# A change to a kernel

A Trainium2 kernel in raw Bass. Each change is traced through the code before it is run; then its result is given, and at the end why.

## The inputs

From the reference program:

~~~python
kernel_name = 'mk_conv_seq_d2_conv_nchw128_3ca195'
~~~

The reference program's inputs, by name, type and shape:

~~~text
x: float32 [32, 128, 56, 56]
L0_conv_dw_kernel: float32 [128, 1, 7, 7]
L0_conv_dw_bias: float32 [128]
L0_conv_ln_gamma: float32 [128]
L0_conv_ln_beta: float32 [128]
L0_conv_Wg: float32 [128, 8]
L0_conv_bg: float32 [8]
L0_conv_W1: float32 [8, 128, 512]
L0_conv_b1: float32 [8, 512]
L0_conv_W2: float32 [8, 512, 128]
L0_conv_b2: float32 [8, 128]
L0_conv_layer_scale: float32 [128, 1, 1]
L1_conv_w1: float32 [8, 128]
L1_conv_b1: float32 [8]
L1_conv_g1: float32 [8]
L1_conv_be1: float32 [8]
L1_conv_m1: float32 [8]
L1_conv_v1: float32 [8]
L1_conv_wh: float32 [128, 8]
L1_conv_bh: float32 [128]
L1_conv_ww: float32 [128, 8]
L1_conv_bw: float32 [128]
L1_conv_wc: float32 [128, 128, 3, 3]
L1_conv_bc: float32 [128]
L1_conv_g2: float32 [128]
L1_conv_be2: float32 [128]
L1_conv_m2: float32 [128]
L1_conv_v2: float32 [128]
~~~

## The kernel

This version passes the check below. Parts that the changes do not touch are left out, as marked.

~~~python
# ... lines 1 to 5 stand in the diff
BF16 = mybir.dt.bfloat16
U32 = mybir.dt.uint32
I32 = mybir.dt.int32
U16 = mybir.dt.uint16
ALU = mybir.AluOpType
ACT = mybir.ActivationFunctionType
AX_X = mybir.AxisListType.X
C = 128
# ... lines 14 to 19 left out
E = 8
NH = 4
KT = 49
CHK = 7
NCHK = KT // CHK
BLOCKS = 4
# ... lines 26 to 32 stand in the diff
POSITIONS_USED = 130
FIRST_BLOCK = 1 + CLASSES
LEAST_BLOCKS = FIRST_BLOCK + 784
ROWS = 128 * (LEAST_BLOCKS + CLASSES)
FIRST_PART = 13
def plan(n_images):
# ... lines 39 to 43 left out
    return dict(N=n_images, T=tokens, CAP=cap, PR=pairs, J=pairs * KT, LAST=blocks - (TILES - 1) * BLOCKS)
class Steps:
    def __init__(self, eng, sem, per_round):
        self.eng, self.sem, self.per_round, self.base, self.k = eng, sem, per_round, 0, 0
# ... lines 48 to 50 left out
    def done(self, ins):
        self.k += 1
        ins.then_inc(self.sem, 1)
        self.eng.wait_ge(self.sem, self.base + self.k)
def column(v):
    return v.rearrange("(c o) -> c o", o=1)
def row(v, partitions):
    return v.rearrange("(a c) -> a c", a=1).to_broadcast([partitions, v.shape[0]])
def set_identity(pool, ident, sem):
    pool.memset(ident, 0.0).then_inc(sem, 1)
    pool.wait_ge(sem, 1)
    pool.affine_select(out=ident, in_=ident, compare_op=ALU.not_equal, fill=1.0, base=0,
                       pattern=[[-1, 128]], channel_multiplier=1).then_inc(sem, 1)
def conv_norm_phase(nc, s, x, dw_kernel, dw_bias, bands, conv, xn, ln_gamma, ln_beta, Wg, bg, logits):
    N, PR = s["N"], s["PR"]
# ... lines 66 to 85 left out
    with ExitStack() as ctx:
        sb = lambda name, shape, dt=F32: ctx.enter_context(nc.sbuf_tensor(name, shape, dt))
        sem = lambda name: ctx.enter_context(nc.semaphore(name))
# ... lines 89 to 110 left out
        taps_in, bias_in, vec_in = sem("taps_in"), sem("bias_in"), sem("vec_in")
        band_set, band_out, margins_set = sem("band_set"), sem("band_out"), sem("margins_set")
        ident_set, ones_set, turner_set, sums_done, shift_set = map(
            sem, ("ident_set", "ones_set", "turner_set", "sums_done_n", "shift_set"))
# ... lines 115 to 133 left out
        def half_stored(eng, hf):
            for b in range(RB):
                eng.wait_ge(rows_out[b], 32 * (NPAIR // RB) * (hf + 1))
        @block.sync
        def _(sp):
            sp.dma_start(taps[:], dw_kernel.rearrange("c o kh kw -> c (o kh kw)").rearrange("c (kh kw) -> c kh kw", kh=KS)).then_inc(taps_in, 16)
            sp.dma_start(bias_all[:], row(dw_bias, 128)).then_inc(bias_in, 16)
# ... lines 141 to 201 left out
        def _(pool):
            pool.memset(turner[:, 0:C], -1.0 / C).then_inc(ident_set, 1)
            pool.wait_ge(ident_set, 1)
            pool.affine_select(out=turner[:, 0:C], in_=turner[:, 0:C], compare_op=ALU.not_equal, fill=1.0 - 1.0 / C, base=0,
                               pattern=[[-1, C]], channel_multiplier=1).then_inc(ident_set, 1)
# ... lines 207 to 251 left out
        def _(act):
            act.wait_ge(margins_set, 1)
            act.wait_ge(bias_in, 16)
# ... lines 255 to 303 left out
        def _(pe):
# ... lines 305 to 336 left out
            pe.wait_ge(ident_set, 2)
# ... lines 338 to 343 left out
                        pe.wait_ge(rows_ready, NPAIR)
                    chunk(i - LAG)
# ... lines 346 to 353 stand in the diff
        self.xn, self.xy, self.slots = xn, xy, slots
        self.chunks = s["PR"] * NCHK
        self.chunk = [sb(f"chunk{i}", [128, CHK, C]) for i in range(self.STAGED)]
        self.twice = [sb(f"twice{i}", [128, CHK, 2, C]) for i in range(self.DOUBLED)]
        self.chunk_in = [sem(f"chunk_in{i}") for i in range(self.STAGED)]
        self.copied = sem("copied")
        self.scattered = [sem(f"scattered{i}") for i in range(self.DOUBLED)]
        self.chunks_scattered = sem("chunks_scattered")
    def load(self, pool, n):
        g, ch = divmod(n, NCHK)
        i = n % self.STAGED
        pool.dma_start(self.chunk[i][:].rearrange("p k c -> p (k c)"),
                       self.xn[g * 128:(g + 1) * 128, ch * CHK * C:(ch + 1) * CHK * C]).then_inc(self.chunk_in[i], 16)
    def landed(self, pool, n):
        turn, i = divmod(n, self.DOUBLED)
        pool.wait_ge(self.scattered[i], (turn + 1) * CHK * 16)
        pool.sem_inc(self.chunks_scattered, 1)
    def put(self, pool, n, limit):
        i, d = n % self.STAGED, n % self.DOUBLED
        pool.wait_ge(self.chunk_in[i], (n // self.STAGED + 1) * 16)
        if n >= self.DOUBLED:
            pool.wait_ge(self.scattered[d], (n // self.DOUBLED) * CHK * 16)
        pool.tensor_copy(self.twice[d][:], self.chunk[i][:].unsqueeze(2).to_broadcast([128, CHK, 2, C])).then_inc(self.copied, 1)
        pool.wait_ge(self.copied, n + 1)
        if n + self.STAGED < self.chunks:
            self.load(pool, n + self.STAGED)
        for j in range(CHK):
            at = j * self.chunks + n
            pool.indirect_dma_start(
                out=self.xy[:, :], out_offset=bass.IndirectOffsetOnAxis(ap=self.slots[:, at:at + 1], axis=0),
# ... lines 384 to 387 left out
class Picks:
    def __init__(self, nc, ctx, s, gates):
        sb = lambda name, shape, dt=F32: ctx.enter_context(nc.sbuf_tensor(name, shape, dt))
# ... lines 391 to 396 stand in the diff
        self.where = sb("where", [128, POSITIONS, 2, E], U32)
# ... lines 398 to 404 stand in the diff
    EV = EG // 2
# ... lines 406 to 409 left out
    RANK_GROUPS = [(c, min(c + 5, ALL)) for c in range(0, ALL, 5)]
# ... lines 411 to 415 left out
    EDGE = E * MARKS
    assert MARKS * STEP == GR
    with ExitStack() as ctx:
        sb = lambda name, shape, dt=F32: ctx.enter_context(nc.sbuf_tensor(name, shape, dt))
        sem = lambda name: ctx.enter_context(nc.semaphore(name))
        area = sb("area", [128, 3 * E * J])
        prio = area[:, 0:E * J].rearrange("p (e j) -> p e j", e=E)
        temp = area[:, E * J:2 * E * J]
        late = area[:, 2 * E * J:3 * E * J].bitcast(BF16)
        pick = [late[:, c * E * J:(c + 1) * E * J].rearrange("p (e j) -> p e j", e=E) for c in (1, 0)]
# ... lines 426 to 437 stand in the diff
        code, code0 = (t[:].rearrange("p (k g) -> p k g", k=CHK) for t in (picks.code, picks.code0))
        slots_k = slots[:].rearrange("p (k g) -> p k g", k=CHK)
# ... lines 440 to 451 stand in the diff
        zeros = sb("zeros", [128, 2 * C])
# ... lines 453 to 462 left out
        fresh, done_by, shift = (spent[:, i * E * EDGE:(i + 1) * E * EDGE].rearrange("p (e i) -> p e i", e=E) for i in range(3))
        free = area[:, ALL * J // 2:]
# ... lines 465 to 469 left out
        tails_u = sb("tails_u", [128, CLASSES], U32)
# ... lines 471 to 474 left out
        total = ctx.enter_context(nc.psum_tensor("total", [128, GROUPS, 512], F32))
        lower = ctx.enter_context(nc.psum_tensor("lower", [128, 2, 512], F32))
        sums = ctx.enter_context(nc.psum_tensor("sums", [128, 2, 512], F32))
        extra = ctx.enter_context(nc.psum_tensor("extra", [128, 2, 512], F32))
        sum_bank = [sums[:, 0, :], sums[:, 1, :], lower[:, 0, :], lower[:, 1, :]]
        early_bank = total[:, 1, :]
        low_bank = [total[:, 0, :], extra[:, 0, :], extra[:, 1, :], sums[:, 0, :], sums[:, 1, :], lower[:, 0, :], lower[:, 1, :]]
        mid_ready, signs_ready, count_ready, total_ready = (
            [sem(f"{n}{h}") for h in range(GROUPS)] for n in ("mid_ready", "signs_ready", "count_ready", "total_ready"))
        consts_set, ramps_set, dve_step, exp_ask, exp_done, above_counted, above_total, zeros_set = map(
            sem, ("consts_set", "ramps_set", "dve_step", "exp_ask", "exp_done", "above_counted", "above_total", "zeros_set"))
        pool_step = sem("pool_step")
        ties_set, ties_summed, flags_set, class_summed, sums_copied, class_lower, placed = map(
# ... lines 488 to 493 stand in the diff
        def by_token(t):
            return t.unsqueeze(1).to_broadcast([128, E, J])
        def group(t, h):
# ... lines 497 to 513 stand in the diff
            sp.wait_ge(zeroed, 48 + 16 * CLASSES)
        @block.gpsimd
        def _(pool):
# ... lines 517 to 522 stand in the diff
                pool.memset(enough[:, h * EG + EV:(h + 1) * EG], float(2 * CAP - 128 * J))
            pool.memset(cand[:], 0.5)
# ... lines 525 to 530 left out
            limit = pool.to_reg(ROWS - 1)
            for n in range(scatter.STAGED):
                scatter.load(pool, n)
# ... lines 534 to 558 left out
            pool.wait_ge(zeroed, 48 + 16 * CLASSES)
# ... lines 560 to 563 left out
        def _(act):
            act.wait_ge(exp_ask, 1)
            act.activation(top[1], top[1], ACT.Exp).then_inc(exp_done, 1)
            for r in range(SEARCH_STEPS):
                for h in range(GROUPS):
                    act.wait_ge(mid_ready[h], r + 1)
                    for i in range(EG - EV):
                        e = h * EG + EV + i
                        last = act.activation(junk[:, e, :], prio[:, e, :], ACT.Sign, bias=minus_mid[:, e:e + 1],
                                              accum_out=count[:, e:e + 1])
                    last.then_inc(signs_ready[h], 1)
            act.wait_ge(ramps_set, 1)
            for i, (c0, c1) in enumerate(SUM_GROUPS):
                act.wait_ge(class_summed, 1 + i)
                for c in range(c0, c1):
                    last = act.activation(run[:, c, 1:GR + 1], sum_bank[i % 4][:, (c - c0) * GR:(c - c0 + 1) * GR], ACT.Copy,
# ... lines 580 to 582 left out
            act.wait_ge(zeroed, 48)
            clear_tails(act, CLASSES // 2, CLASSES)
            act.wait_ge(table_set, 1)
            act.dma_start(tables.where[0:1, 0:128, :, :], where_rows[:, 0, :, :]).then_inc(table_out, 16)
            act.dma_start(tables.where[0:1, 128:POSITIONS, :, :], where_rows[0:REST, 1, :, :]).then_inc(table_out, 16)
            act.dma_start(chunks_row[0:1, 0:128, :], chunks_f[:, 0, :]).then_inc(table_out, 16)
            act.dma_start(chunks_row[0:1, 128:POSITIONS, :], chunks_f[0:REST, 1, :]).then_inc(table_out, 16)
# ... lines 590 to 595 stand in the diff
                    pe.wait_ge(count_ready[h], r + 1)
                    pe.wait_ge(signs_ready[h], r + 1)
                    pe.matmul(total[:, h, 0:EG], ones[:], group(count, h), start=True, stop=True).then_inc(total_ready[h], 1)
            pe.wait_ge(above_counted, 1)
            pe.matmul(total[:, 0, 0:E], ones[:], count[:], start=True, stop=True).then_inc(above_total, 1)
            pe.wait_ge(ramps_set, 1)
            pe.wait_ge(ties_set, 1)
            for out, by in ((sums, ones_b), (lower, below_b)):
                for h in range(2):
                    for k in range(CHK):
                        last = pe.matmul(out[:, h, 0:EG * GR], by[:], tie[:, h * EG:(h + 1) * EG, k, :],
                                         start=(k == 0), stop=(k == CHK - 1))
            last.then_inc(ties_summed, 1)
            for i, (c0, c1) in enumerate(SUM_GROUPS):
# ... lines 610 to 619 left out
            def class_ranks(i):
                c0, c1 = RANK_GROUPS[i]
# ... lines 622 to 633 left out
        def _(dve):
            own = Steps(dve, dve_step, 10 ** 6)
            do = own.done
            def fold(out, of, op, temp, n, parts=1):
# ... lines 638 to 641 left out
                do(last)
                do(dve.tensor_tensor(quarter, half[:, 0:2, :], half[:, 2:4, :], op))
# ... lines 644 to 667 stand in the diff
                        dve.wait_ge(total_ready[h], r)
                        do(dve.tensor_tensor(group(hit, h), total[:, h, 0:EG], group(enough, h), ALU.is_ge))
                        if r == 1:
                            do(dve.scalar_tensor_tensor(group(enough, h), group(hit, h), 4.0 * 128 * J, group(enough, h),
# ... lines 672 to 677 left out
                    for i in range(EV):
                        e = h * EG + i
                        last = dve.tensor_scalar(junk[:, e, :], prio[:, e, :], cand[:, e:e + 1], 0.0, ALU.is_ge, ALU.add,
                                                 accum_out=count[:, e:e + 1])
# ... lines 682 to 685 left out
            do(dve.scalar_tensor_tensor(bound[:], hit[:], 0.5 ** SEARCH_STEPS, low[:], ALU.mult, ALU.add))
            for e in range(E):
# ... lines 688 to 694 stand in the diff
            do(dve.memset(ahead[:, :, 0, :], 0.0))
            for e in range(E):
                last = dve.tensor_scalar(tie[:, e], prio_k[:, e], bound[:, e:e + 1], 2.0 ** e, ALU.is_equal, ALU.mult)
            last.then_inc(ties_set, 1)
            for e in range(E):
                last = dve.tensor_scalar(kept[:, e], prio_k[:, e], bound[:, e:e + 1], 2.0 ** e, ALU.is_gt, ALU.mult)
            do(last)
            dve.wait_ge(ties_set, 1)
            for k in range(1, CHK):
                do(dve.tensor_tensor(ahead[:, :, k], ahead[:, :, k - 1], tie[:, :, k - 1], ALU.add))
# ... lines 705 to 717 left out
            def bits(out, of, temp):
                do(dve.tensor_tensor(temp[:, 0:4], of[:, 0:4], of[:, 4:8], ALU.add))
                do(dve.tensor_tensor(temp[:, 4:6], temp[:, 0:2], temp[:, 2:4], ALU.add))
                do(dve.tensor_tensor(out, temp[:, 4], temp[:, 5], ALU.add))
# ... lines 722 to 727 left out
            def place_classes(bank, before, c0, c1, g0, g1):
                G = g1 - g0
                ranks = bank[:, 0:(c1 - c0) * G].rearrange("p (c g) -> p c g", g=G)
                do(dve.tensor_tensor(ranks, ranks, before, ALU.add))
                for c in range(c0, c1):
                    do(dve.copy_predicated(place[:, :, g0:g1], flags[:, c, :, g0:g1].bitcast(U16),
                                           ranks[:, c - c0, :].unsqueeze(1).to_broadcast([128, CHK, G])))
                dve.sem_inc(placed, 1)
            def rank_within(g0, g1):
                for d in range(1, CHK):
                    out = inner[:, 1:, g0:g1] if d == 1 else same[:, 0:CHK - d, g0:g1]
                    do(dve.tensor_tensor(out, code[:, d:, g0:g1], code[:, 0:CHK - d, g0:g1], ALU.is_equal))
# ... lines 740 to 742 left out
                do(dve.tensor_tensor(slots_k[:, :, g0:g1], place[:, :, g0:g1], inner[:, :, g0:g1], ALU.add))
            def whole_part(t):
# ... lines 745 to 752 stand in the diff
            do(dve.tensor_copy(block_in[:, 1:], blocks_c[:]))
            do(dve.tensor_tensor_scan(block_in[:], one_c[:], block_in[:], 0.0, ALU.mult, ALU.add))
# ... lines 755 to 760 left out
            dve.tensor_scalar(tails_u[0:1, :], tail_block[0:1, :], 128.0, None, ALU.mult).then_inc(tails_set, 1)
# ... lines 762 to 766 left out
            dve.wait_ge(class_lower, 1)
            place_classes(early_bank, early_run[:, :, 0:G0], 0, ALL, 0, G0)
# ... lines 769 to 774 stand in the diff
            whole_part(marks[:, :, 1:MARKS])
            do(dve.tensor_tensor(marks[:, :, MARKS], block_at, blocks_c[:], ALU.add))
# ... lines 777 to 783 left out
            do(dve.tensor_tensor(fresh, seen[:, :, E:], seen[:, :, 0:EDGE], ALU.subtract))
            do(dve.tensor_tensor_scan(flat(done_by), flat(edge_on[:]), flat(fresh), 0.0, ALU.mult, ALU.add))
# ... lines 786 to 788 left out
            do(dve.tensor_tensor(flat(fresh)[:, 0:last_i], flat(shift)[:, 1:], flat(shift)[:, 0:last_i], ALU.subtract))
            for h in range(2):
                do(dve.tensor_scalar(rank[:, h, :], done_by[:, :, EDGE - 1], rank_base[:, h:h + 1], None, ALU.add))
            for h in range(2):
                for e in range(E):
                    at = rank[:, h, e:e + 1]
# ... lines 795 to 800 left out
            do(dve.tensor_tensor(address[:], address[:], origin[:].unsqueeze(1).to_broadcast([128, 2, E]), ALU.add))
# ... lines 802 to 808 left out
            do(dve.tensor_tensor(used[:], used[:], dump[:].unsqueeze(1).to_broadcast([128, 2, E]), ALU.mult))
            dve.tensor_tensor(where_rows[:, :, 1, :], address[:], used[:], ALU.add).then_inc(table_set, 1)
            for i, (c0, c1) in enumerate(RANK_GROUPS):
                dve.wait_ge(class_lower, 2 + i)
                place_classes(low_bank[i % len(low_bank)], run[:, c0:c1, G0:GR], c0, c1, G0, GR)
            dve.wait_ge(placed, 1 + NRG)
            set_slots(G0, GR)
# ... lines 816 to 822 stand in the diff
    RING = E
    AHEAD = 5
    chunks_scattered = scatter.chunks_scattered
    with ExitStack() as ctx:
        sb = lambda name, shape, dt=F32: ctx.enter_context(nc.sbuf_tensor(name, shape, dt))
        sem = lambda name: ctx.enter_context(nc.semaphore(name))
        halves = xy.rearrange("r (h c) -> (r h) c", h=2)
# ... lines 830 to 840 stand in the diff
        hid = [sb(f"hid{h}", [128, NH, NT]) for h in range(2)]
        yt = [sb(f"yt{h}", [C, NT]) for h in range(2)]
        xt_ps = [ctx.enter_context(nc.psum_tensor(f"xt_ps{h}", [128, 512], F32)) for h in range(2)]
# ... lines 844 to 851 stand in the diff
        hid_done, hid_ready = sem("hid_done"), sem("hid_ready")
        y_done, yt_ready = sem("y_done"), sem("yt_ready")
        back_done, out_ready = sem("back_done"), sem("out_ready")
        block = ctx.enter_context(nc.Block())
        def rounds(eng, turn):
            for e in range(E):
                turn(e, e, 0, True, False, False)
            with eng.Fori(1, TILES - 2) as q:
# ... lines 860 to 863 left out
            for e in range(E):
# ... lines 865 to 885 stand in the diff
                return [sp.snap(r, donate=True, min_val=0, max_val=2 * ROWS - 256 + 1) for r in regs]
            def load(t, e, q, fresh, blocks):
                i = e % RING
                if not fresh:
                    sp.wait_ge(turned, t - RING + 1)
                at = addresses(q, e, 0, blocks)
                sp.wait_ge(chunks_scattered, sp.value_load(tables.chunks[0:1, bass.ds(q, 1), e:e + 1].rearrange("p q e -> p (q e)"),
                                                           min_val=1, max_val=PR * NCHK))
                for k in range(blocks):
                    sp.dma_start(rows_in[i][:, k, :], halves[bass.ds(at[k], 256), :].rearrange("(p h) c -> p h c", h=2)[:, 0, :]
                                 ).then_inc(tile_in[i], 16)
            def store(t, e, q, blocks):
                i = e % RING
                sp.wait_ge(out_ready, t + 1)
                at = addresses(q, e, 1, blocks)
                for k in range(blocks):
                    sp.dma_start(halves[bass.ds(at[k], 256), :].rearrange("(p h) c -> p h c", h=2)[:, 0, :], rows_out[i][:, k, :]
# ... lines 903 to 905 left out
            def turn(t, e, q, first, last, before_last):
                if not (last and e + AHEAD >= E):
                    wraps = e + AHEAD >= E
                    load(t + AHEAD, (e + AHEAD) % E, q + wraps, first and not wraps,
# ... lines 910 to 912 left out
            for i in range(RING):
# ... lines 914 to 930 stand in the diff
                    pe.wait_ge(xt_ready, t - 1)
                for k in range(blocks):
                    last = pe.transpose(xt_ps[e % 2][:, k * 128:(k + 1) * 128], rows_in[e][:, k, :], ident[:])
                last.then_inc(turned, 1)
            def up(t, e, fresh, cols):
                pe.wait_ge(xt_ready, t + 1)
                for f in range(NH):
                    if not fresh:
                        pe.wait_ge(hid_ready, t * NH + f - NH + 1)
# ... lines 940 to 946 stand in the diff
                    last = pe.matmul(y_ps[:, 0:cols], w2_sb[e][:, f, :], hid[e % 2][:, f, 0:cols],
                                     start=(f == 0), stop=(f == NH - 1))
                last.then_inc(y_done, 1)
            def columns_to_rows(t, e, fresh, blocks):
                pe.wait_ge(yt_ready, t + 1)
                if not fresh:
                    pe.wait_ge(out_ready, t)
                for k in range(blocks):
                    last = pe.transpose(back_ps[:, k, :], yt[e % 2][:, k * 128:(k + 1) * 128], ident[:])
                last.then_inc(back_done, 1)
            rows_to_columns(0, 0, 0, True, BLOCKS)
            def turn(t, e, q, first, last, before_last):
                blocks = LAST if last else BLOCKS
                wraps = e + 1 == E
                up(t, e, first and e == 0, blocks * 128)
                if not (last and wraps):
                    rows_to_columns(t + 1, (e + 1) % E, q + wraps, first and e == 0,
                                    LAST if last or before_last and wraps else BLOCKS)
                if not (first and e < 1):
                    down(t - 1, (e - 1) % E, first and e == 1, (blocks if e >= 1 else BLOCKS) * 128)
                if not (first and e < 2):
                    columns_to_rows(t - 2, (e - 2) % E, first and e == 2, blocks if e >= 2 else BLOCKS)
# ... lines 969 to 971 left out
            columns_to_rows(end - 2, E - 2, False, LAST)
# ... lines 973 to 979 stand in the diff
                    if f == 0 and not (first and e < 2):
                        act.wait_ge(y_done, t - 1)
                    act.wait_ge(hid_done, t * NH + f + 1)
                    act.activation(hid[e % 2][:, f, 0:cols], hid_ps[f][:, 0:cols], ACT.Gelu,
                                   bias=b1_cols[:, e * NH + f:e * NH + f + 1]).then_inc(hid_ready, 1)
# ... lines 985 to 997 stand in the diff
                    dve.wait_ge(hid_done, t * NH - NH)
                dve.tensor_copy(xt[e % 2][:, 0:cols], xt_ps[e % 2][:, 0:cols]).then_inc(xt_ready, 1)
            def scale(t, e, fresh, cols):
                dve.wait_ge(y_done, t + 1)
                if not fresh:
                    dve.wait_ge(back_done, t - 1)
                dve.tensor_scalar(yt[e % 2][:, 0:cols], y_ps[:, 0:cols], b2_cols[:, e:e + 1], scale_col[:, 0:1],
                                  ALU.add, ALU.mult).then_inc(yt_ready, 1)
            def result(t, e, q, fresh, blocks):
                dve.wait_ge(back_done, t + 1)
                if not fresh:
                    dve.wait_ge(tile_out[e], q * (16 * BLOCKS))
                dve.tensor_copy(rows_out[e][:, 0:blocks, :], back_ps[:, 0:blocks, :]).then_inc(out_ready, 1)
            def split_gates():
                own = Steps(dve, gate_step, 10 ** 6)
                do = own.done
                code, code0 = picks.code, picks.code0
# ... lines 1015 to 1042 left out
def output_phase(nc, s, x, xn, xy, ln_beta, slots, gates, logits, out, p):
    PR, N = s["PR"], s["N"]
# ... lines 1045 to 1056 left out
    with ExitStack() as ctx:
        sb = lambda name, shape, dt=F32: ctx.enter_context(nc.sbuf_tensor(name, shape, dt))
        sem = lambda name: ctx.enter_context(nc.semaphore(name))
        ident = sb("ident_o", [128, 128])
# ... lines 1061 to 1087 left out
        ident_set, const_in, eps_set, const_turned, const_copied, const_step, root_ask, root_done, const_ready, margins_set, zero_set = map(
# ... lines 1089 to 1096 left out
        dve_step = sem("dve_o_step")
# ... lines 1098 to 1110 left out
        def _(sp):
# ... lines 1112 to 1114 left out
            for group in (vec, small):
                for n, dst in group.items():
                    sp.dma_start(dst[:], column(p[n])).then_inc(const_in, 16)
            def load_z(g, ch, first):
                if not first:
                    sp.wait_ge(tp_done, (g - 1) * NCHK + ch + 1)
                sp.dma_start(z[ch], xn[bass.ds(g * 128, 128), ch * CC:(ch + 1) * CC]).then_inc(xn_in[ch], 16)
            def load_x(g, b):
                sp.dma_start(summed[b][:].rearrange("c (n q) -> c n q", n=2),
                             x_v[:, bass.ds(g * 2, 2), :]).then_inc(x_in[b], 16)
# ... lines 1125 to 1138 left out
        def _(pool):
# ... lines 1140 to 1144 left out
            def set_index(n, slot):
                pool.tensor_tensor(index[slot][:], slots[:].rearrange("p (k g) -> p k g", k=CHK)[:, :, n],
                                   zero[:].to_broadcast([128, CHK]), ALU.add).then_inc(index_set, 1)
# ... lines 1148 to 1170 left out
        def _(pe):
            pe.wait_ge(ident_set, 2)
            pe.wait_ge(const_in, 17 * 16)
            wc_v = wc_rows.rearrange("o (c t) -> o t c", t=9)
            for t in range(9):
                if t >= 1:
                    pe.wait_ge(const_copied, t)
                pe.transpose(cpre[:, 0:C], wc_v[:, t, :], ident[:]).then_inc(const_turned, 1)
# ... lines 1179 to 1181 left out
            pe.transpose(cpre[0:RED, 256:384], ww_rows[:], ident[:]).then_inc(const_turned, 1)
# ... lines 1183 to 1196 left out
            def body(g, b, first, last_pair, first_prev=False):
# ... lines 1198 to 1203 left out
                for ch in range(NCHK):
# ... lines 1205 to 1214 left out
                    if ch in LAST_CHUNK:
                        bank(img, i)
                        bank(img, i + 1)
                        at = g * 2 + img
                        pe.wait_ge(pooled_ready, at + 1)
                        pe.matmul(ap[0:RED, 0:A], w1_t[:], pooled[:], start=True, stop=True).then_inc(att1_done, 1)
                        bank(img, i + 2)
                        pe.wait_ge(att_ready, at + 1)
# ... lines 1223 to 1239 left out
        def _(act):
# ... lines 1241 to 1245 left out
            def conv_out(g, b, i, fresh):
# ... lines 1247 to 1254 left out
                act.dma_start(out_v[:, bass.ds(g * 2 + img, 1), hb * HB * W:(hb + 1) * HB * W],
                              outb[o][:].unsqueeze(1)).then_inc(out_done[o], 16)
            def weights(at):
                act.wait_ge(att2_done, at + 1)
# ... lines 1259 to 1286 left out
        def _(dve):
# ... lines 1288 to 1300 left out
            own = Steps(dve, const_step, 10 ** 6)
# ... lines 1302 to 1308 left out
            do(dve.tensor_tensor(shift1[:], small["b1"][:], small["m1"][:], ALU.subtract))
# ... lines 1310 to 1333 left out
            def attend(g, b, img, last):
                at = g * 2 + img
# ... lines 1336 to 1346 left out
                dve.wait_ge(att1_done, at + 1)
# ... lines 1348 to 1353 left out
                dve.wait_ge(weigh_ready, at + 1)
# ... lines 1355 to 1358 left out
                dve.wait_ge(half_scaled, at + 1)
# ... lines 1360 to 1369 left out
def build(nc, x, dw_kernel, dw_bias, ln_gamma, ln_beta, Wg, bg, W1, b1, W2, b2, layer_scale,
          w1, ab1, g1, be1, m1, v1, wh, bh, ww, bw, wc, bc, g2, be2, m2, v2, out):
    s = plan(x.shape[0])
    bands = nc.dram_tensor("bands", (C * KS, 2 * H), F32).ap()
    conv = nc.dram_tensor("conv", (2, C, H, s["N"] // 2 * W), F32).ap()
    xy = nc.dram_tensor("xy", (ROWS + 1, 2 * C), F32).ap()
    xn = nc.dram_tensor("xn", (s["PR"] * 128, KT * C), F32).ap()
    with ExitStack() as ctx:
        logits = ctx.enter_context(nc.sbuf_tensor("logits", [128, E, s["J"]], F32))
        conv_norm_phase(nc, s, x, dw_kernel, dw_bias, bands, conv, xn, ln_gamma, ln_beta, Wg, bg, logits)
# ... lines 1380 to 1389 stand in the diff
_INS = ["x"] + ["L0_conv_" + n for n in ("dw_kernel", "dw_bias", "ln_gamma", "ln_beta", "Wg", "bg", "W1", "b1", "W2", "b2", "layer_scale")] \
    + ["L1_conv_" + n for n in ("w1", "b1", "g1", "be1", "m1", "v1", "wh", "bh", "ww", "bw", "wc", "bc", "g2", "be2", "m2", "v2")]
def kernel(**inputs):
    import numpy as _np
    import concourse.bacc as _bacc
    from concourse import mybir as _mybir
    from concourse.bass_utils import run_bass_kernel_spmd as _run
    nc = _bacc.Bacc("TRN2", target_bir_lowering=False, num_devices=1)
    arrays, args = {}, []
    for name in _INS:
        a = _np.ascontiguousarray(inputs[name])
        arrays[f"in_{name}_dram"] = a
        args.append(nc.dram_tensor(f"in_{name}_dram", a.shape, _mybir.dt.from_np(a.dtype), kind="ExternalInput").ap())
    shape = inputs["x"].shape
    args.append(nc.dram_tensor("out_dram", shape, _mybir.dt.float32, kind="ExternalOutput").ap())
# ... lines 1405 to 1407 left out
~~~

## The check

Each version is built for the chip and then run in the instruction-level simulator with its race detector on. The run must end, and the outputs must be finite and agree with the reference within bounds. A version can fail by a data race, a semaphore race, a deadlock, NaN or inf, wrong values, a read of memory that it has not written, or a refusal by the build. The simulator fills memory that was never written with NaN and refuses most reads of bytes that still belong to an earlier tile. The race detector takes semaphore waits and drains, with what follows from them, as order. Queue order serves between TensorE's matmuls and transposes, except in the row-tile case below; on another engine it does not order a compute instruction's write after an earlier compute instruction's read, whatever the distance. It also counts as data races, when nothing orders them, two engines on one PSUM bank and 32-partition quadrant, reads included; two matmuls from different row tiles of one tiling mode into one bank and quadrant; and two Pool instructions in which different Q7 cores both read or both write the same 16 partitions, the cores being counted from each operand's start partition. A wait on an engine's compute instruction covers its earlier compute instructions. Most reads of SBUF or PSUM bytes last written under another tensor's name are refused, padding included.

## Change 1, to the kernel above

~~~diff
--- before.py
+++ after.py
@@ -1,5 +1,5 @@
 from contextlib import ExitStack
-from itertools import count
+import itertools
 import concourse.bass as bass
 from concourse import mybir
 F32 = mybir.dt.float32
@@ -26,7 +26,7 @@
 LN_EPS = 1e-6
 BN_EPS = 1e-5
 SEARCH_STEPS = 24
-EARLY = 8
+EARLY = 6
 CLASSES = E * (E + 1) // 2
 TILES = 33
 POSITIONS = TILES * BLOCKS
@@ -346,8 +346,8 @@
             for m in range(PER_HALF, CHUNKS):
                 chunk(m)
 class Scatter:
-    STAGED = 3
-    DOUBLED = 3
+    STAGED = 2
+    DOUBLED = 2
     def __init__(self, nc, ctx, s, xn, xy, slots):
         sb = lambda name, shape, dt=F32: ctx.enter_context(nc.sbuf_tensor(name, shape, dt))
         sem = lambda name: ctx.enter_context(nc.semaphore(name))
@@ -391,6 +391,13 @@
         J = s["J"]
         self.top = [gates[:, c, :] for c in range(2)]
         self.code, self.code0 = (sb(n, [128, J], BF16) for n in ("code", "code0"))
+class Experts:
+    def __init__(self, nc, ctx):
+        sb = lambda name, shape, dt=F32: ctx.enter_context(nc.sbuf_tensor(name, shape, dt))
+        self.w1_sb = [sb(f"w1_sb{e}", [C, NH * 128]) for e in range(E)]
+        self.b1_rows, self.b2_rows, self.scale_col = sb("b1_rows", [E * NH, 128]), sb("b2_rows", [E, C]), sb("scale_col", [C, 1])
+        self.b1_cols, self.b2_cols, self.beta_e = sb("b1_cols", [128, E * NH]), sb("b2_cols", [C, E]), sb("beta_e", [C, 1])
+        self.ident = sb("ident_e", [128, 128])
 class Tables:
     def __init__(self, nc, ctx, s):
         sb = lambda name, shape, dt: ctx.enter_context(nc.sbuf_tensor(name, shape, dt))
@@ -398,7 +405,7 @@
         self.chunks = sb("chunks_of_tile", [128, TILES, E], U32)
 def class_of(a, b):
     return a * E - a * (a - 1) // 2 + b - a
-def route_phase(nc, s, logits, xy, slots, picks, tables, scatter):
+def route_phase(nc, s, logits, xy, slots, picks, tables, experts, scatter, ln_beta, W1, b1, b2, layer_scale):
     PR, J, CAP = s["PR"], s["J"], s["CAP"]
     GROUPS = 2
     EG = E // GROUPS
@@ -426,12 +433,12 @@
         whole = area[:].bitcast(BF16)
         assert ALL * J <= 5 * E * J
         flags = whole[:, 0:ALL * J].rearrange("p (c k g) -> p c k g", c=ALL, k=CHK)
-        junk = sb("junk", [128, E, J], BF16)
         both = logits[:].rearrange("p e j -> p (e j)").bitcast(BF16)
         by_chunk = lambda t: t.rearrange("p e (k g) -> p e k g", k=CHK)
         tie = by_chunk(both[:, 0:E * J].rearrange("p (e j) -> p e j", e=E))
         kept = by_chunk(both[:, E * J:2 * E * J].rearrange("p (e j) -> p e j", e=E))
         temp_b = temp.bitcast(BF16)
+        junk = temp_b[:, 0:E * J].rearrange("p (e j) -> p e j", e=E)
         ahead = by_chunk(temp_b[:, 0:E * J].rearrange("p (e j) -> p e j", e=E))
         taken = by_chunk(temp_b[:, E * J:2 * E * J].rearrange("p (e j) -> p e j", e=E))
         top = picks.top
@@ -440,12 +447,15 @@
         first, rel = (sb(n, [128, J]) for n in ("first", "rel"))
         place = first[:].rearrange("p (k g) -> p k g", k=CHK)
         same, inner = (rel[:].bitcast(BF16)[:, i * J:(i + 1) * J].rearrange("p (k g) -> p k g", k=CHK) for i in range(2))
+        w1_sb, b1_rows, b2_rows, scale_col, b1_cols, b2_cols, beta_e, ident = (
+            experts.w1_sb, experts.b1_rows, experts.b2_rows, experts.scale_col, experts.b1_cols, experts.b2_cols, experts.beta_e,
+            experts.ident)
         ones, ones_b = sb("ones_r", [128, 128]), sb("ones_b", [128, 128], BF16)
         below_b = sb("below_b", [128, 128], BF16)
         bound, low, cand, count, hit, need, minus_mid, enough, weight = (
             sb(n, [128, E]) for n in ("bound", "low", "cand", "count", "hit", "need", "minus_mid", "enough", "weight"))
         keep_on, early_on = sb("keep_on", [128, ALL, GR + 1], BF16), sb("early_on", [128, ALL, G0 + 1], BF16)
-        junk_f = junk[:].rearrange("p e j -> p (e j)").bitcast(F32)
+        junk_f = late[:, 0:E * J].bitcast(F32)
         tie_run = junk_f[:, 0:E * (GR + 1)].rearrange("p (e g) -> p e g", e=E)
         tie_from = junk_f[:, E * (GR + 1):E * (2 * GR + 1)].rearrange("p (e g) -> p e g", e=E)
         run, early_run = sb("run", [128, ALL, GR + 1]), sb("early_run", [128, ALL, G0 + 1])
@@ -488,6 +498,8 @@
             sem, ("ties_set", "ties_summed", "flags_set", "class_summed", "sums_copied", "class_lower", "placed"))
         tails_set, table_set, table_out, zeroed = map(sem, ("tails_set", "table_set", "table_out", "zeroed"))
         early_set = sem("early_set")
+        ident_set, bias_in, bias_turned, shift_done, bias_set, w1_in = map(
+            sem, ("ident_e_set", "bias_in", "bias_turned", "shift_done", "bias_set", "w1_in"))
         block = ctx.enter_context(nc.Block())
         def flat(t):
             return t.rearrange("p c g -> p (c g)")
@@ -497,17 +509,27 @@
             return t[:, h * EG:(h + 1) * EG]
         def by_expert(a):
             return [(a, slice(a, E), slice(class_of(a, a), class_of(a, a) + E - a))]
+        numbers = itertools.count()
         def clear_tails(eng, c0, c1):
-            for c in range(c0, c1):
-                at = eng.value_load(tails_u[0:1, c:c + 1], min_val=0, max_val=ROWS - 128)
-                eng.dma_start(xy[bass.ds(at, 128), :], zeros[:]).then_inc(zeroed, 16)
+            for a in range(c0, c1, 9):
+                at = [eng.alloc_register(f"tail{next(numbers)}") for c in range(a, a + 9)]
+                eng.reg_load(at, tails_u[0:1, a:a + 9])
+                for r in at:
+                    eng.dma_start(xy[bass.ds(eng.snap(r, donate=True, min_val=0, max_val=ROWS - 128), 128), :], zeros[:]
+                                  ).then_inc(zeroed, 16)
         @block.sync
         def _(sp):
             sp.wait_ge(zeros_set, 1)
-            for b0, b1 in ((0, FIRST_BLOCK), (LEAST_BLOCKS, ROWS // 128)):
-                sp.dma_start(xy[b0 * 128:b1 * 128, :].rearrange("(a p) c -> p a c", p=128),
-                             zeros[:].unsqueeze(1).to_broadcast([128, b1 - b0, 2 * C])).then_inc(zeroed, 16)
+            for r0, r1 in ((0, FIRST_BLOCK), (LEAST_BLOCKS, ROWS // 128)):
+                sp.dma_start(xy[r0 * 128:r1 * 128, :].rearrange("(a p) c -> p a c", p=128),
+                             zeros[:].unsqueeze(1).to_broadcast([128, r1 - r0, 2 * C])).then_inc(zeroed, 16)
             sp.dma_start(xy[ROWS:ROWS + 1, :], zeros[0:1, :]).then_inc(zeroed, 16)
+            sp.dma_start(b1_rows[:], b1.rearrange("e (q f) -> (e q) f", q=NH)).then_inc(bias_in, 16)
+            sp.dma_start(b2_rows[:], b2).then_inc(bias_in, 16)
+            sp.dma_start(beta_e[:], column(ln_beta)).then_inc(bias_in, 16)
+            sp.dma_start(scale_col[:], layer_scale.rearrange("c a b -> c (a b)")).then_inc(bias_in, 16)
+            for e in range(E):
+                sp.dma_start(w1_sb[e][:], W1[e]).then_inc(w1_in, 16)
             sp.wait_ge(zeroed, 48)
             sp.wait_ge(tails_set, 1)
             clear_tails(sp, 0, CLASSES // 2)
@@ -517,6 +539,7 @@
             step = Steps(pool, pool_step, 10 ** 6)
             do = step.done
             pool.memset(zeros[:], 0.0).then_inc(zeros_set, 1)
+            set_identity(pool, ident[:], ident_set)
             pool.memset(ones[:], 1.0)
             for h in range(GROUPS):
                 pool.memset(enough[:, h * EG:h * EG + EV], float(CAP))
@@ -590,6 +613,16 @@
             act.wait_ge(table_out, 64)
         @block.tensor
         def _(pe):
+            pe.wait_ge(ident_set, 2)
+            pe.wait_ge(bias_in, 64)
+            pe.transpose(extra[:, 0, 0:E * NH], b1_rows[:], ident[0:E * NH, 0:E * NH])
+            pe.transpose(extra[:, 0, 128:128 + E], b2_rows[:], ident[0:E, 0:E]).then_inc(bias_turned, 1)
+            pe.wait_ge(w1_in, E * 16)
+            for e in range(E):
+                for f in range(NH):
+                    last = pe.matmul(extra[:, 1, e * NH + f:e * NH + f + 1], w1_sb[e][:, f * 128:(f + 1) * 128], beta_e[:],
+                                     start=True, stop=True)
+            last.then_inc(shift_done, 1)
             pe.wait_ge(consts_set, 2)
             for r in range(SEARCH_STEPS):
                 for h in range(GROUPS):
@@ -644,24 +677,30 @@
                 do(dve.tensor_tensor(out, quarter[:, 0, :], quarter[:, 1, :], op))
             for c in range(2):
                 fold(top[c], logits, ALU.max, temp, J)
-                do(dve.tensor_tensor(junk[:], logits[:], by_token(top[c]), ALU.is_equal))
+                do(dve.tensor_tensor(junk, logits[:], by_token(top[c]), ALU.is_equal))
                 do(dve.tensor_copy(pick[c][:, 0, :], junk[:, 0, :]))
                 for e in range(1, E):
                     do(dve.tensor_tensor(pick[c][:, e, :], pick[c][:, e - 1, :], junk[:, e, :], ALU.add))
-                do(dve.scalar_tensor_tensor(pick[c], pick[c], 1.0, junk[:], ALU.is_equal, ALU.mult))
+                do(dve.scalar_tensor_tensor(pick[c], pick[c], 1.0, junk, ALU.is_equal, ALU.mult))
                 if c == 0:
                     do(dve.scalar_tensor_tensor(logits[:], pick[0], -3.0e38, logits[:], ALU.mult, ALU.add))
             dve.tensor_tensor(top[1], top[1], top[0], ALU.subtract).then_inc(exp_ask, 1)
-            do(dve.tensor_tensor(junk[:], pick[0], pick[1], ALU.add))
+            do(dve.tensor_tensor(junk, pick[0], pick[1], ALU.add))
             dve.wait_ge(exp_done, 1)
             do(dve.tensor_scalar(rel[:], top[1], 1.0, None, ALU.add))
             do(dve.reciprocal(top[0], rel[:]))
             do(dve.tensor_tensor(top[1], top[1], top[0], ALU.mult))
             do(dve.tensor_scalar(first[:], top[0], -0.5, None, ALU.add))
-            do(dve.scalar_tensor_tensor(prio, junk[:], -1.0, by_token(first[:]), ALU.add, ALU.add))
+            do(dve.scalar_tensor_tensor(prio, junk, -1.0, by_token(first[:]), ALU.add, ALU.add))
             dve.wait_ge(consts_set, 2)
             for h in range(GROUPS):
                 dve.sem_inc(mid_ready[h], 1)
+            dve.wait_ge(bias_turned, 1)
+            dve.tensor_copy(b1_cols[:], extra[:, 0, 0:E * NH]).then_inc(bias_set, 1)
+            dve.tensor_copy(b2_cols[:], extra[:, 0, 128:128 + E]).then_inc(bias_set, 1)
+            dve.wait_ge(shift_done, 1)
+            dve.wait_ge(bias_set, 2)
+            dve.tensor_tensor(b1_cols[:], b1_cols[:], extra[:, 1, 0:E * NH], ALU.add).then_inc(bias_set, 1)
             for r in range(SEARCH_STEPS):
                 for h in range(GROUPS):
                     if r:
@@ -688,7 +727,7 @@
                 last = dve.tensor_scalar(junk[:, e, :], prio[:, e, :], bound[:, e:e + 1], 0.0, ALU.is_gt, ALU.add,
                                          accum_out=count[:, e:e + 1])
             last.then_inc(above_counted, 1)
-            prio_k, pick0_k, junk_k = by_chunk(prio), by_chunk(pick[0]), by_chunk(junk[:])
+            prio_k, pick0_k = by_chunk(prio), by_chunk(pick[0])
             dve.wait_ge(ramps_set, 1)
             dve.memset(inner[:, 0, :], 0.0)
             dve.memset(place, 0.0)
@@ -745,8 +784,6 @@
                 do(dve.tensor_scalar(t, t, MAGIC, None, ALU.add))
                 do(dve.tensor_scalar(t, t, MAGIC, None, ALU.subtract))
             rank_within(0, GR)
-            do(dve.tensor_tensor(junk_k, pick0_k, kept, ALU.mult))
-            bits(code0, junk_k, junk_k)
             dve.wait_ge(sums_copied, len(SUM_GROUPS))
             do(dve.tensor_scalar(blocks_c[:], rows_c[:, 0:CLASSES], 1.0 / 128, 127.0 / 128 - 0.5 + 1.0 / 256, ALU.mult, ALU.add))
             whole_part(blocks_c[:])
@@ -769,6 +806,8 @@
             dve.wait_ge(placed, 1)
             set_slots(0, G0)
             dve.sem_inc(early_set, 1)
+            do(dve.tensor_tensor(tie, pick0_k, kept, ALU.mult))
+            bits(code0, tie, tie)
             do(dve.tensor_tensor_scan(flat(run[:]), flat(keep_on[:]), flat(run[:]), 0.0, ALU.mult, ALU.add))
             dve.tensor_copy(marks[:, :, 0], block_at)
             do(dve.tensor_scalar(marks[:, :, 1:MARKS], run[:, 0:CLASSES, STEP:GR:STEP], 1.0 / 128, -0.5 + 1.0 / 256, ALU.mult, ALU.add))
@@ -816,7 +855,7 @@
             dve.wait_ge(table_out, 64)
             dve.tensor_reduce(tables.chunks[0:1, :, :], chunks_row[0:1, :, :].rearrange("p (q j) e -> p q e j", j=BLOCKS),
                               AX_X, ALU.max)
-def expert_phase(nc, s, xy, picks, gates, tables, scatter, ln_beta, W1, b1, W2, b2, layer_scale):
+def expert_phase(nc, s, xy, picks, gates, tables, experts, scatter, W2):
     PR, J, LAST = s["PR"], s["J"], s["LAST"]
     NT = BLOCKS * 128
     FAR_KEY = 512.0
@@ -830,11 +869,8 @@
         code1, key0, key1, swap = (sb(n, [128, J], BF16) for n in ("code1", "key0", "key1", "swap"))
         weight0 = sb("weight0", [128, J])
         gate_step = sem("gate_step")
-        w1_sb = [sb(f"w1_sb{e}", [C, NH * 128]) for e in range(E)]
+        w1_sb, b1_cols, b2_cols, scale_col, ident = experts.w1_sb, experts.b1_cols, experts.b2_cols, experts.scale_col, experts.ident
         w2_sb = [sb(f"w2_sb{e}", [128, NH, C]) for e in range(E)]
-        b1_rows, b2_rows, scale_col = sb("b1_rows", [E * NH, 128]), sb("b2_rows", [E, C]), sb("scale_col", [C, 1])
-        b1_cols, b2_cols, beta_e = sb("b1_cols", [128, E * NH]), sb("b2_cols", [C, E]), sb("beta_e", [C, 1])
-        ident = sb("ident_e", [128, 128])
         rows_in = [sb(f"rows_in{i}", [128, BLOCKS, C]) for i in range(RING)]
         rows_out = [sb(f"rows_out{i}", [128, BLOCKS, C]) for i in range(RING)]
         xt = [sb(f"xt{h}", [C, NT]) for h in range(2)]
@@ -844,8 +880,7 @@
         hid_ps = [ctx.enter_context(nc.psum_tensor(f"hid_ps{f}", [128, 512], F32)) for f in range(NH)]
         y_ps = ctx.enter_context(nc.psum_tensor("y_ps", [128, 512], F32))
         back_ps = ctx.enter_context(nc.psum_tensor("back_ps", [128, BLOCKS, C], F32))
-        ident_set, bias_in, bias_turned, shift_done, bias_set, weights_in = map(
-            sem, ("ident_e_set", "bias_in", "bias_turned", "shift_done", "bias_set", "weights_in"))
+        w2_in = sem("w2_in")
         tile_in = [sem(f"tile_in{i}") for i in range(RING)]
         tile_out = [sem(f"tile_out{i}") for i in range(RING)]
         turned, xt_ready = sem("turned_e"), sem("xt_ready")
@@ -865,21 +900,15 @@
                 turn((TILES - 1) * E + e, e, TILES - 1, False, True, False)
         @block.gpsimd
         def _(pool):
-            set_identity(pool, ident[:], ident_set)
             limit = pool.to_reg(ROWS - 1)
             for n in range(EARLY, PR * NCHK):
                 scatter.put(pool, n, limit)
             scatter.landed(pool, PR * NCHK - 1)
         @block.sync
         def _(sp):
-            sp.dma_start(b1_rows[:], b1.rearrange("e (q f) -> (e q) f", q=NH)).then_inc(bias_in, 16)
-            sp.dma_start(b2_rows[:], b2).then_inc(bias_in, 16)
-            sp.dma_start(beta_e[:], column(ln_beta)).then_inc(bias_in, 16)
-            sp.dma_start(scale_col[:], layer_scale.rearrange("c a b -> c (a b)")).then_inc(bias_in, 16)
             for e in range(E):
-                sp.dma_start(w1_sb[e][:], W1[e]).then_inc(weights_in, 16)
-                sp.dma_start(w2_sb[e][:], W2[e].rearrange("(q f) c -> f q c", q=NH)).then_inc(weights_in, 16)
-            numbers = count()
+                sp.dma_start(w2_sb[e][:], W2[e].rearrange("(q f) c -> f q c", q=NH)).then_inc(w2_in, 16)
+            numbers = itertools.count()
             def addresses(q, e, way, blocks):
                 regs = [sp.alloc_register(f"row{next(numbers)}") for k in range(blocks)]
                 sp.reg_load(regs, tables.where[0:1, bass.ds(q * BLOCKS, blocks), way, e])
@@ -914,17 +943,6 @@
                 sp.wait_ge(tile_out[i], 16 * (BLOCKS * (TILES - 1) + LAST))
         @block.tensor
         def _(pe):
-            pe.wait_ge(ident_set, 2)
-            pe.wait_ge(bias_in, 64)
-            pe.transpose(xt_ps[0][:, 0:E * NH], b1_rows[:], ident[0:E * NH, 0:E * NH])
-            pe.transpose(xt_ps[0][:, 128:128 + E], b2_rows[:], ident[0:E, 0:E]).then_inc(bias_turned, 1)
-            pe.wait_ge(weights_in, 2 * E * 16)
-            for e in range(E):
-                for f in range(NH):
-                    last = pe.matmul(y_ps[:, e * NH + f:e * NH + f + 1], w1_sb[e][:, f * 128:(f + 1) * 128], beta_e[:],
-                                     start=True, stop=True)
-            last.then_inc(shift_done, 1)
-            pe.wait_ge(bias_set, 3)
             def rows_to_columns(t, e, q, fresh, blocks):
                 pe.wait_ge(tile_in[e], q * (16 * BLOCKS) + 16 * blocks)
                 if not fresh:
@@ -940,7 +958,9 @@
                     pe.matmul(hid_ps[f][:, 0:cols], w1_sb[e][:, f * 128:(f + 1) * 128], xt[e % 2][:, 0:cols],
                               start=True, stop=True).then_inc(hid_done, 1)
             def down(t, e, fresh, cols):
-                if not fresh:
+                if fresh:
+                    pe.wait_ge(w2_in, E * 16)
+                else:
                     pe.wait_ge(yt_ready, t)
                 pe.wait_ge(hid_ready, t * NH + NH)
                 for f in range(NH):
@@ -973,7 +993,6 @@
             columns_to_rows(end - 1, E - 1, False, LAST)
         @block.scalar
         def _(act):
-            act.wait_ge(bias_set, 3)
             def turn(t, e, q, first, last, before_last):
                 cols = (LAST if last else BLOCKS) * 128
                 for f in range(NH):
@@ -985,13 +1004,6 @@
             rounds(act, turn)
         @block.vector
         def _(dve):
-            dve.wait_ge(bias_turned, 1)
-            dve.tensor_copy(b1_cols[:], xt_ps[0][:, 0:E * NH]).then_inc(bias_set, 1)
-            dve.tensor_copy(b2_cols[:], xt_ps[0][:, 128:128 + E]).then_inc(bias_set, 1)
-            dve.wait_ge(shift_done, 1)
-            dve.wait_ge(bias_set, 2)
-            dve.tensor_tensor(b1_cols[:], b1_cols[:], y_ps[:, 0:E * NH], ALU.add).then_inc(bias_set, 1)
-            dve.wait_ge(bias_in, 64)
             def columns(t, e, fresh, cols):
                 dve.wait_ge(turned, t + 1)
                 if not fresh:
@@ -1380,10 +1392,10 @@
         slots = ctx.enter_context(nc.sbuf_tensor("slots", [128, s["J"]], U32))
         gates = ctx.enter_context(nc.sbuf_tensor("gates", [128, 2, s["J"]], F32))
         with ExitStack() as own:
-            picks, tables = Picks(nc, own, s, gates), Tables(nc, own, s)
+            picks, tables, experts = Picks(nc, own, s, gates), Tables(nc, own, s), Experts(nc, own)
             scatter = Scatter(nc, own, s, xn, xy, slots)
-            route_phase(nc, s, logits, xy, slots, picks, tables, scatter)
-            expert_phase(nc, s, xy, picks, gates, tables, scatter, ln_beta, W1, b1, W2, b2, layer_scale)
+            route_phase(nc, s, logits, xy, slots, picks, tables, experts, scatter, ln_beta, W1, b1, b2, layer_scale)
+            expert_phase(nc, s, xy, picks, gates, tables, experts, scatter, W2)
         params = dict(w1=w1, b1=ab1, g1=g1, be1=be1, m1=m1, v1=v1, wh=wh, bh=bh, ww=ww, bw=bw, wc=wc, bc=bc,
                       g2=g2, be2=be2, m2=m2, v2=v2)
         output_phase(nc, s, x, xn, xy, ln_beta, slots, gates, logits, out, params)
~~~

### Trace

1. The hunks, in order.
- `count` import becomes `itertools`.
- `EARLY` goes 8 to 6.
- `STAGED` and `DOUBLED` go 3 to 2.
- New `Experts` holds w1, the bias tensors, scale, beta and ident.
- `route_phase` takes experts and the weights.
- `junk` becomes `temp_b[:, 0:E*J]`; `junk_f` becomes `late[:, 0:E*J]`.
- Six semaphores move into routing.
- `clear_tails` loads nine registers at a time.
- SP loads biases and W1; Pool sets ident.
- PE turns biases into `extra[:, 0]` and beta shifts into `extra[:, 1]`; DVE copies them out.
- `code0` is formed later, in `tie`.
- `expert_phase` loses the bias work, and waits for `w2_in` in `down`.

2. Does every use of `count` survive? The expert phase calls `itertools.count()`. Routing's `numbers = itertools.count()` does not touch the local `count` tensor. Tail ranges are a = 0, 9 on SP and 18, 27 on ACT, each covering nine of 36 classes. That gives 36 DMAs, so `48 + 16 * CLASSES` = 624 is reached. The many-register load form already appears in `addresses` with four registers. A limit on nine is not something the Trainium skill states.

3. Scatter with two buffers. Put 0 waits for `chunk_in[0]` ≥ 16, copies, waits `copied` ≥ 1 and loads chunk 2 into slot 0. Put 2 waits for `scattered[0]` ≥ 112, which is all seven scatters of put 0, before overwriting `twice[0]`. Put 55 waits for `chunk_in[1]` ≥ 28*16 and `scattered[1]` ≥ 27*112. The closing `landed` for 55 expects 28*112. Each threshold is the complete sum for its buffer. The calls to `landed` inside `put` are in left-out lines.

4. Does `EARLY` = 6 fit the rest? The expert loop starts at `range(EARLY, PR * NCHK)`. The routing half and the definition of `G0` are left out. The early bank needs fewer columns if `G0` follows `EARLY`, and a group of five classes over at most 56 columns takes 280 of 512.

5. Space. Here J is 392. Added: w1 16384 bytes, ident, b1_rows and b2_rows 512 each, b1_cols 128, and small columns, about 18 KB. Removed: one chunk 3584, one twice 7168 and junk 6272, so 17024. Growth is about 1 KB per partition in routing. The full total cannot be formed.

6. Bias work. `ident_set` gets 1 from the memset and 1 from the select, so PE's wait for 2 is met. Four DMAs make `bias_in` 64, and eight make `w1_in` 128. None of these wait on search work, and SP's only earlier wait is `zeros_set`, from Pool's first memset. No cycle arises. DVE reads `extra[:, 0]` while PE may write `extra[:, 1]`, a separate bank. `dve.wait_ge(bias_set, 2)` orders the in-place add after the copy, and the add has one PSUM input. Later PE use of `extra` follows `count_ready`, incremented by DVE after that add's read. The third `bias_set` increment is not waited on by name, but later `do` waits on DVE cover it.

7. Removed expert waits include `bias_set` 3 on PE and ACT, `bias_in` on DVE, W1 on PE. PE in routing waits both DMA groups, and DVE's later waits cover b1_cols. W2 is read first by `down(0, 0, True, ...)` at e = 1, and `fresh` takes `pe.wait_ge(w2_in, E * 16)`. Eight W2 DMAs give 128. Closed, with the two phases being separate blocks.

8. `junk` over `temp` before the search. `fold` ends in `do`, then junk is written. The c = 0 reads of junk end with `do`, before the second fold writes temp. `prio` reads junk under `do` before `mid_ready` rises. ACT's first junk write is ordered behind that. In the search, DVE takes the lower EV experts of each half and ACT the others, so their junk rows are disjoint. Round r+1 follows the total of round r.

9. `junk_f` over `pick[1]`. The comprehension `for c in (1, 0)` puts pick[0] at late[EJ:2EJ] and pick[1] at late[0:EJ]. The printed last read of pick[1] is `do(dve.tensor_tensor(junk, pick[0], pick[1], ALU.add))`. The tie work needs 8*(2*56+1) = 904 words of 1568. Flags also cover part of late, but their writing lines are left out; their values depend on `kept`.

10. What follows `above_counted`? `ahead` is also `temp_b[:, 0:E*J]`, exactly the new bytes of junk. Eight instructions write `junk[:, e, :]` and the last does `.then_inc(above_counted, 1)`. DVE does not wait for that. Next come `dve.wait_ge(ramps_set, 1)`, `dve.memset(inner[:, 0, :], 0.0)`, `dve.memset(place, 0.0)` and `do(dve.memset(ahead[:, :, 0, :], 0.0))`. For every e the memset writes columns 0 to 55 of row e, bytes that junk's e-th instruction writes in full.

11. Does any wait order the pair? `above_counted` is waited on by PE only. The printed tie sequence has no `above_total` wait before the memset. `ramps_set` belongs to constants that PE and ACT also wait for; its increment is left out, and nothing printed ties it to this count. The `do` sits after the memset, so it orders only later work. The previous `do`, on `bound`, precedes the junk writes. The two sets of writes are on DVE with queue order alone, and queue order is credited by the check between TensorE instructions. Before the change, `junk` was a separate tensor, and ahead's bytes had last been used by fold, behind many waits.

12. Would the values suffer? An in-order drain would normally leave the memset's zeros last. The Trainium skill says of VectorE that the DRAIN is not a data-visibility fence, although its measured stale case is a read after a write. The likely result is therefore a race report, not a wrong number. How strictly write-after-write on one engine is judged is the remaining doubt.

13. Moved `code0`. `tie` was last read by DVE under `do` and by PE before `ties_summed`. pick[0] lies above the 5*E*J bound of flags, though `free` begins at `ALL * J // 2` and its users are left out. No printed write between the old and new places touches pick[0] or kept.

14. Weighing. Semaphore totals, banks and the two-deep buffers close. The one open pair is the junk writes of the above count against the `ahead` memset, unordered on every schedule. The forecast is a data race on `area`, with a pass possible if queue order is accepted for two DVE writes.

Verdict before the run: it fails with a data race (chance of passing: 42 in 100).

### Result

The version failed with a data race.

~~~text
RaceCondition: Single-core race (core 0)
WRITE(area) without proper synchronization with prior op WRITE(area) which is DVE instruction #1569, but this WRITE is only synchronized with DVE instructions through #1568.
Prior Instruction I-12133 : DVE TensorScalarPtr wait:S[dve_step]>=176 out=[dt.bfloat16@area_set+12544:[[37632, 128], [1, 784]], dt.float32@count_set:[[8, 128], [1, 1]]] in=[dt.float32@area_set:[[18816, 128], [1, 784]], dt.float32@bound_set:[[8, 128], [1, 1]], 0] op0=AluOpType.is_gt reverse0=False op1=AluOpType.add reverse1=False apply_transpose=False is_tensor_scalar_addr=False is_scalar_tensor_tensor=False is_tensor_tensor_scan=False negate_second_output=False 
Current Instruction I-12144 : DVE Memset out=[dt.uint32@area_set+6272:[[18816, 128], [392, 8], [1, 56]]] mode=Const constant=0  update:S[dve_step]++1
~~~

## Trying a fix

Steps 10 and 11 found it. Prior I-12133 is the first `junk` write, 784 bf16 at 12544, so 4-byte word 6272 of `area`. Current I-12144 is the `ahead` memset at word 6272, eight rows of 56 words; DVE there is ordered only through #1568.

~~~diff
--- before.py
+++ after.py
@@ -732,4 +732,5 @@
             dve.memset(inner[:, 0, :], 0.0)
             dve.memset(place, 0.0)
+            dve.wait_ge(above_counted, 1)
             do(dve.memset(ahead[:, :, 0, :], 0.0))
             for e in range(E):
~~~

`above_counted` rises with the last of the eight `junk` writes, and a wait on it covers the earlier seven, so the memset follows all of them. DVE raises it before waiting, so no cycle arises, and no total or space changes. What remains is a fault hidden behind the first, most likely around `pick[0]` and the moved `code0`, where users of `free` are left out. A pass is likelier than not. Chance of passing: 80 in 100.

The patched version passed the check.

The run confirms the pair named in steps 10 and 11, and that no further fault stood behind it in the check; the patched version was not run on a chip. The patch cures the fault: the wait puts all eight `junk` writes before the `ahead` memset. It gives up only any overlap of those writes with the memset and keeps the whole change. The wait could equally stand right after the increment of `above_counted`.

## Why change 1 failed

The deciding rule is the check's: a wait or a drain, or what follows from one, must order two VectorE writes to the same bytes, because among compute instructions queue order serves only between TensorE's matmuls and transposes. Before the change `junk` was a tensor of its own, so these writes could not meet `ahead`. Harm on a chip is unclear: the Trainium skill's VectorE page says that the DRAIN is not a data-visibility fence, but its measured stale case is a read after a write.

The trace in hindsight. The forecast was right, by the right cause: steps 10 and 11 decided it. The false numbers come from J, which is 784 (the message's row of 18816 words in `area` is 3*E*J), and from the column count, which is J / CHK = 112.
- Step 3: "Put 55" is taken as the last; the last is put 111, with waits for 56*16 and 55*112, and the closing `landed` expects 56*112.
- Step 4: "at most 56 columns"; there are 112 in all, and the definition of `G0` is left out, so "280 of 512" is unsupported.
- Step 5: "J is 392"; with 784, `junk` is 12544 bytes, so 23296 bytes go and 18088 come, a saving of 5208 and not "Growth is about 1 KB".
- Step 9: "904 words of 1568"; it is 8*(2*112+1) = 1800 of 3136.
- Step 10: "columns 0 to 55"; they are 0 to 111 in bf16.

The first result settles the doubt of step 12: for this check queue order alone does not order two VectorE writes to the same bytes. Steps 3, 4, 6, 9, 11 and 13 leaned partly on left-out lines; in step 6 these are the lines that increment `count_ready`.

To carry over. When a scratch tensor is folded into a shared area, list each view of those bytes and check that a wait or a drain, or what follows from one, separates each use through one view from the next use through another wherever one of the two writes, even when both are VectorE instructions in one queue.
